# A change to a kernel

A Trainium2 kernel in raw Bass. Each change is traced through the code before it is run; then its result is given, and at the end why.

## The inputs

From the reference program:

~~~python
kernel_name = 'mk_flamingo_gated_d4_seqx_r8_47ca67'
~~~

The reference program's inputs, by name, type and shape:

~~~text
x: float32 [64, 64, 256]
ctx_2048: float32 [64, 64, 256]
_lenS2: int32 [64]
g_xattn: float32 [4]
g_ffn: float32 [4]
L0_ffn_router_weight: float32 [16, 256]
L0_ffn_router_bias: float32 [16]
L0_ffn_gate_up_proj: float32 [16, 256, 512]
L0_ffn_gate_up_proj_bias: float32 [16, 512]
L0_ffn_down_proj: float32 [16, 256, 256]
L0_ffn_down_proj_bias: float32 [16, 256]
L1_ffn_w_gate_up: float32 [1408, 256]
L1_ffn_w_down: float32 [256, 704]
L1_ffn_norm_weight: float32 [256]
L2_xattn_context_lens: int32 [1]
L2_xattn_Wq: float32 [256, 256]
L2_xattn_bq: float32 [256]
L2_xattn_gq: float32 [256]
L2_xattn_Wk: float32 [256, 256]
L2_xattn_bk: float32 [256]
L2_xattn_gk: float32 [256]
L2_xattn_Wv: float32 [256, 256]
L2_xattn_bv: float32 [256]
L2_xattn_Wk_img: float32 [256, 256]
L2_xattn_bk_img: float32 [256]
L2_xattn_gk_img: float32 [256]
L2_xattn_Wv_img: float32 [256, 256]
L2_xattn_bv_img: float32 [256]
L2_xattn_Wo: float32 [256, 256]
L2_xattn_bo: float32 [256]
L2_ffn_w_router: float32 [256, 128]
L2_ffn_w_gate: float32 [256, 1024]
L2_ffn_w_up: float32 [256, 1024]
L2_ffn_w_down: float32 [128, 256]
L2_ffn_amplitudes: float32 [128, 8, 2]
L2_ffn_expert_scale: float32 [128]
L2_ffn_shared_w_gate: float32 [256, 256]
L2_ffn_shared_w_up: float32 [256, 256]
L2_ffn_shared_w_down: float32 [256, 256]
L3_xattn_w_q: float32 [256, 256]
L3_xattn_b_q: float32 [256]
L3_xattn_w_k: float32 [256, 256]
L3_xattn_b_k: float32 [256]
L3_xattn_w_v: float32 [256, 256]
L3_xattn_b_v: float32 [256]
L3_xattn_w_k_img: float32 [256, 256]
L3_xattn_b_k_img: float32 [256]
L3_xattn_w_v_img: float32 [256, 256]
L3_xattn_b_v_img: float32 [256]
L3_xattn_w_o: float32 [256, 256]
L3_xattn_b_o: float32 [256]
L3_xattn_g_q: float32 [256]
L3_xattn_g_k: float32 [256]
L3_xattn_g_k_img: float32 [256]
L3_ffn_Wg: float32 [256, 8]
L3_ffn_w1: float32 [8, 256, 1024]
L3_ffn_w2: float32 [8, 1024, 256]
~~~

## The kernel

This version passes the check below. Parts that the changes do not touch are left out, as marked.

~~~python
from contextlib import ExitStack
import concourse.bass as bass
from concourse import mybir
F32 = mybir.dt.float32
BF16 = mybir.dt.bfloat16
U32 = mybir.dt.uint32
I32 = mybir.dt.int32
ALU = mybir.AluOpType
ACT = mybir.ActivationFunctionType
AX_X = mybir.AxisListType.X
P = 128
BATCH, SEQ, DIM = 64, 64, 256
TILES = BATCH * SEQ // P
KC = DIM // P
LN_EPS = 1e-5
PIECES = 3
# ... lines 17 to 47 left out
    def __init__(self, eng, sem, step=0, per=0, base=0):
        self.eng, self.sem, self.step, self.per, self.base, self.n = eng, sem, step, per, base, 0
# ... lines 50 to 57 left out
        self.nc, self.ctx, self.sems, self.used = nc, ctx, ExitStack(), []
        sb = self.sb
        self.xs = sb(ctx, "xs", [P, TILES, DIM], F32)
        self.ident = sb(ctx, "ident", [P, P], F32)
# ... lines 62 to 67 left out
    def sb(self, ctx, name, shape, dt):
        return ctx.enter_context(self.nc.sbuf_tensor(name, shape, dt))
    def ps(self, ctx, name, shape, dt=F32):
        return ctx.enter_context(self.nc.psum_tensor(name, shape, dt))
    def sem(self, name):
        handle = self.sems.enter_context(self.nc.semaphore(name))
        self.used.append(handle.num)
        return handle
# ... lines 76 to 88 left out
def phase_front(core, x, ctx_tiles, g_xattn, g_ffn, ctxT_dram, q_pieces, k_pieces, n_pieces, pairs):
# ... lines 90 to 98 left out
    turned, copied, ct_stored, w_turned, w_copied, w_stored = (core.sem("fr_" + k) for k in ("tu", "co", "cs", "wt", "wc", "ws"))
# ... lines 100 to 102 left out
    sel_made, squared, summed, rooted, clamped, inverted, n_turned, n_copied, spread, normed, n_hi, n_rest, n_mid, n_lo, n_stored = (
# ... lines 104 to 106 left out
    with ExitStack() as ctx:
        sb = core.sb
# ... lines 109 to 128 left out
        psN = core.ps(ctx, "fr_psN", [P, 4, 512])
        def group(g):
            return slice(g * G, (g + 1) * G)
        with nc.Block() as block:
# ... lines 133 to 247 left out
            def _(act):
# ... lines 249 to 288 left out
                for m in range(n_w):
                    act.wait_ge(w_turned, m + 1)
                    act.activation(wt[:, m, :, :], psN[:, m, :].rearrange("p (k o) -> p k o", k=KC), ACT.Copy).then_inc(w_copied, 1)
# ... lines 292 to 295 left out
            def _(dve):
# ... lines 297 to 305 left out
                def root(g):
# ... lines 307 to 309 left out
                    dve.reciprocal(nrm[:, :, :, :], nrm[:, :, :, :]).then_inc(inverted, 1)
# ... lines 311 to 351 left out
def zero_rows(core, rows):
    tiles = rows.rearrange("(t p) d -> p t d", p=P)
    n = T0 // ZERO_DMAS
    def issue(pool, t):
        for k in (t,) if t < TILES - 1 else range(t, ZERO_DMAS):
            pool.dma_start(tiles[:, k * n:(k + 1) * n, :],
                           core.zeros[:, :].rearrange("p (a d) -> p a d", a=1).broadcast_to([P, n, ROW])).then_inc(core.rows_zeroed, 16)
    return issue
def phase_norms(core, name, prefetch=None):
# ... lines 361 to 384 left out
def phase_project(core, name, E, result, weight_rows=None, weight_cols=None, bias=None, yT_all=None, squares=None):
# ... lines 386 to 389 left out
    with ExitStack() as ctx:
# ... lines 391 to 398 left out
        with nc.Block() as block:
            @block.sync
            def _(sp):
# ... lines 402 to 405 left out
                if bias is not None:
                    sp.dma_start(b[:, :], bias.rearrange("(a n) -> a n", a=1).broadcast_to([P, E])).then_inc(bias_loaded, 16)
# ... lines 408 to 440 left out
            def _(act):
                def step(s, v):
                    t, u = s + 1, (v + 1) % 2
                    if valid(t):
# ... lines 445 to 448 left out
                        act.activation(stage[:, u, :, :], psT[:, u, 0:KC * P].rearrange("p (k c) -> p k c", k=KC), ACT.Copy).then_inc(staged, 1)
# ... lines 450 to 480 left out
def phase_topk(core, name, E, K, lg_all, score_all, gate, kind, capacity=None):
    nc = core.nc
    T = TILES
    chain, found, exped, posed, ioted = (core.sem(name + n) for n in ("_ch", "_fd", "_ex", "_ps", "_io"))
    with ExitStack() as ctx:
# ... lines 486 to 490 left out
        den = core.sb(ctx, name + "_den", [P, 2, T], F32)
# ... lines 492 to 586 left out
HEADS, HD = 8, 8
# ... lines 588 to 592 left out
HALF = P // 2
def phase_split(core, name, src, pieces, l2norm):
# ... lines 595 to 598 left out
    chain, zready, p_ready, r_ready, squared, summed, rooted, inverted, turned, copied, spread, used = (
        core.sem(name + k) for k in ("_ch", "_z", "_p", "_r", "_sq", "_sm", "_rt", "_iv", "_tu", "_co", "_sp", "_us"))
# ... lines 601 to 604 left out
    with ExitStack() as ctx:
        z = core.sb(ctx, name + "_zz", [P, 2, G, DIM], F32)
        r = core.sb(ctx, name + "_rr", [P, 2, G, DIM], F32)
        parts = core.sb(ctx, name + "_parts", [P, 2, PIECES, G, DIM], BF16)
        if l2norm:
# ... lines 610 to 613 left out
            spread_sel = core.sb(ctx, name + "_sel", [P, G, H, HD], F32)
            psS = core.ps(ctx, name + "_psS", [P, 512])
            psT = core.ps(ctx, name + "_psT", [P, 512])
            psN = core.ps(ctx, name + "_psN", [P, G, DIM])
        with nc.Block() as block:
            @block.sync
            def _(sp):
# ... lines 621 to 627 left out
                for i in range(NG):
                    for piece in range(PIECES):
                        sp.wait_ge(p_ready, i * PIECES + (piece + 1))
                        sp.dma_start(pieces[i, :, :, piece].rearrange("b h d t c -> (b h) d (t c)"),
                                     parts[:, i % 2, piece, :, :].rearrange("p t c -> p (t c)")).then_inc(stored[i % 2], 16)
# ... lines 633 to 636 left out
            if l2norm:
                @block.gpsimd
                def _(pool):
# ... lines 640 to 642 left out
                    pool.affine_select(out=heads[:, :], in_=heads[:, :], compare_op=ALU.is_ge, fill=0.0, base=0,
                                       pattern=[[-HD, H]], channel_multiplier=1).then_inc(made, 1)
                    pool.affine_select(out=spread_sel[:, :, :, :], in_=spread_sel[:, :, :, :], compare_op=ALU.not_equal, fill=1.0, base=0,
                                       pattern=[[-H, G], [-1, H], [0, HD]], channel_multiplier=1).then_inc(made, 1)
                    pool.wait_ge(made, 4)
                    pool.affine_select(out=heads[:, :], in_=heads[:, :], compare_op=ALU.is_ge, fill=0.0, base=HD - 1,
                                       pattern=[[HD, H]], channel_multiplier=-1).then_inc(made, 1)
                @block.tensor
                def _(pe):
                    pe.wait_ge(made, 5)
                    @looped(pe, NG)
                    def _(i):
# ... lines 655 to 661 left out
                        pe.wait_ge(inverted, i + 1)
                        for k in range(KC):
                            ins = pe.transpose(psT[:, k * P:(k + 1) * P], nrm[:, k, :, :].rearrange("p g h -> p (g h)"), core.ident[:, :])
                        ins.then_inc(turned, 1)
                        pe.wait_ge(copied, i + 1)
                        wait_count(pe, used, i)
                        for g in range(G):
                            ins = pe.matmul(psN[:, g, :], spread_sel[:, g, :, :].rearrange("p h d -> p (h d)"), nrmT[:, :], start=True, stop=True)
                        ins.then_inc(spread, 1)
            @block.scalar
            def _(act):
                def split(i, k):
# ... lines 674 to 678 left out
                    act.activation(parts[:, i % 2, k, :, :], z[:, i % 2, :, :] if k == 0 else r[:, k - 1, :, :], ACT.Copy).then_inc(p_ready, 1)
                for i in range(-1, NG):
# ... lines 681 to 691 left out
                    if front:
                        act.wait_ge(turned, i + 2)
                        act.activation(nrmT[:, :], psT[:, 0:DIM], ACT.Copy).then_inc(copied, 1)
# ... lines 695 to 697 left out
            def _(dve):
                for i in range(-1, NG):
# ... lines 700 to 710 left out
                    if back:
                        dve.wait_ge(zready, i + 1)
                        dve.wait_ge(p_ready, i * PIECES + 1)
                        dve.tensor_tensor(r[:, 0, :, :], z[:, u, :, :], parts[:, u, 0, :, :], ALU.subtract).then_inc(r_ready, 1)
                    if ahead and l2norm:
# ... lines 716 to 718 left out
                        dve.reciprocal(nrm[:, :, :, :], nrm[:, :, :, :]).then_inc(inverted, 1)
                    if back:
                        dve.wait_ge(p_ready, i * PIECES + 2)
                        dve.wait_ge(r_ready, i * 2 + 1)
                        dve.tensor_tensor(r[:, 1, :, :], r[:, 0, :, :], parts[:, u, 1, :, :], ALU.subtract).then_inc(r_ready, 1)
                    if ahead and l2norm:
                        dve.wait_ge(spread, i + 2)
                        dve.wait_ge(zready, i + 2)
                        dve.tensor_tensor(z[:, nu, :, :], z[:, nu, :, :], psN[:, :, :], ALU.mult).then_inc(used, 1)
                        dve.wait_ge(used, i + 2)
def phase_context(core, ctx_tiles, ctxT_dram):
# ... lines 730 to 732 left out
    turned, copied, stored = (core.sem("cx_" + k) for k in ("turned", "copied", "stored"))
    with ExitStack() as ctx:
# ... lines 735 to 737 left out
        with nc.Block() as block:
            @block.sync
            def _(sp):
                for g in range(TILES // G):
                    sp.dma_start(cx[:, g * G:(g + 1) * G, :], ctx_tiles[g * G:(g + 1) * G].rearrange("t p c -> p t c")).then_inc(loaded[g], 16)
                for g in range(TILES // G):
                    tiles = slice(g * G, (g + 1) * G)
# ... lines 745 to 749 left out
            def _(pe):
                for t in range(TILES):
# ... lines 752 to 755 left out
                    for k in range(KC):
                        ins = pe.transpose(psT[:, t % 8, k * P:(k + 1) * P], cx[:, t, k * P:(k + 1) * P], core.ident[:, :])
                    ins.then_inc(turned, 1)
            @block.vector
            def _(dve):
                for t in range(TILES):
                    dve.wait_ge(turned, t + 1)
                    dve.tensor_copy(ct[:, t, :, :], psT[:, t % 8, 0:KC * P].rearrange("p (k c) -> p k c", k=KC)).then_inc(copied, 1)
def phase_attend(core, name, q_pieces, k_pieces, ctxT_dram, gate, scale, with_max, beside=None, prelude=None):
# ... lines 765 to 770 stand in the diff
    V = HD + 1
    LOADS = 4 * len(RUNS)
    S_BANKS = 3 if with_max else 6
    EXP_BUFS = 2 * HEADS if with_max else HEADS + HEADS // 2
    qk_loaded = [core.sem(f"{n}_ql{m}") for m in range(BUFS)]
    ct_loaded = [core.sem(f"{n}_vl{m}") for m in range(2)]
# ... lines 777 to 784 stand in the diff
        qa = core.sb(ctx, n + "_qa", [P, BUFS, HEADS, SLOT_TILES, DIM], BF16)
        ka = core.sb(ctx, n + "_ka", [P, BUFS, HEADS, SLOT_TILES, DIM], BF16)
# ... lines 787 to 796 stand in the diff
        psS = core.ps(ctx, n + "_psS", [P, S_BANKS, 512])
        psV = core.ps(ctx, n + "_psV", [P, 2, DIM])
        psN = None if with_max else core.ps(ctx, n + "_psN", [P, 2, DIM])
        def rows(b, count):
            return slice(HALF * b, HALF * b + count)
        def at_tile(operand, partitions, t, h, columns=slice(0, DIM)):
            return operand[partitions, t // SLOT_TILES % BUFS, h, t % SLOT_TILES, columns]
        def item(t, h):
            if t == 0:
                return h
            return t * (HEADS + 1) - 1 + h + (1 if h >= 2 else 0)
        def turn_item(t):
# ... lines 809 to 814 stand in the diff
            return t * 8 + 4 * b + 2 * g + 1
        def probs(t, h):
            return (t * HEADS + h) % EXP_BUFS
        with nc.Block() as block:
            @block.gpsimd
            def _(pool):
                pool.memset(vt[:, :, :, :, :, :], 0.0).then_inc(made, 1)
                pool.memset(pick[:, :, :, :, :], 0.0).then_inc(made, 1)
                pool.wait_ge(made, 2)
                for g in range(2):
                    pool.memset(vt[:, :, :, g, :, V * g + HD], 1.0).then_inc(made, 1)
                pool.affine_select(out=pick[:, 0, :, :, :], in_=pick[:, 0, :, :, :], compare_op=ALU.not_equal, fill=1.0, base=0,
                                   pattern=[[-V, 2], [-32, 4], [-1, HD]], channel_multiplier=1).then_inc(made, 1)
                pool.affine_select(out=pick[:, 1, :, :, :], in_=pick[:, 1, :, :, :], compare_op=ALU.not_equal, fill=1.0, base=-HD,
                                   pattern=[[-V, 2], [-32, 4], [0, HD]], channel_multiplier=1).then_inc(made, 1)
                pool.wait_ge(made, 6)
                def lay_values(t):
                    i = t // 2
                    pool.wait_ge(ct_loaded[i % 2], 16 * (i // 2 + 1))
                    if t >= 4:
                        pool.wait_ge(pv_done, lump(t - 4, 1, 1) + 1)
                    for g in range(2):
# ... lines 837 to 856 stand in the diff
                pool.wait_ge(added, TILES)
            def load(eng, operand, s):
                m = s % BUFS
                if operand == "k" and s < BUFS:
                    eng.wait_ge(ones_set, s + 1)
                g, first = SLOT_TILES * s // GROUP, SLOT_TILES * s % GROUP
                dst, src = (qa, q_pieces) if operand == "q" else (ka, k_pieces)
                for b in range(2):
                    at = HALF * b
                    for run in RUNS:
                        run_pieces = slice(0, run) if operand == "q" else slice(PIECES - run, PIECES)
                        eng.dma_start(dst[at:at + HD * run, m, :, :, :].rearrange("r h t c -> r h (t c)"),
                                      src[g, b, :, run_pieces, :, first:first + SLOT_TILES].rearrange("h i d t c -> (i d) h (t c)")).then_inc(qk_loaded[m], 16)
                        at += HD * run
            @block.sync
            def _(sp):
# ... lines 873 to 875 left out
                        sp.wait_ge(v_laid, 2 * (2 * (i - 2) + 2))
                    sp.dma_start(ctl[:, i % 2, :, :, :, :, :].rearrange("p t k g h d -> p t (k g h d)"),
                                 ctxT_dram[2 * i:2 * i + 2].rearrange("t p c -> p t c")).then_inc(ct_loaded[i % 2], 16)
                def shift(t):
                    sp.wait_ge(shift_ready, t + 1)
# ... lines 881 to 888 stand in the diff
                load_values(1)
                load(sp, "k", 1)
                if with_max:
                    shift(0)
                load(sp, "q", 2)
                load(sp, "k", 2)
                for t in range(TILES):
                    if with_max and t + 1 < TILES:
                        shift(t + 1)
                    s = t // 2 + 3
                    if s < NS:
                        if s >= BUFS:
                            last = SLOT_TILES * (s - BUFS) + SLOT_TILES - 1
                            for b in range(2):
                                sp.wait_ge(st_done[b], HEADS * (last + 1))
# ... lines 904 to 909 left out
            def _(pe):
                def scores(t, h):
                    k = item(t, h)
                    if h == 0 and t % SLOT_TILES == 0:
                        s = t // SLOT_TILES
# ... lines 915 to 920 stand in the diff
                                            at_tile(ka, rows(b, ROWS), t, h), start=True, stop=True, tile_position=(HALF * b, 0))
                            if f == 1:
                                ins.then_inc(s_done[b], 1)
# ... lines 924 to 930 stand in the diff
                    first = unit(t, h, 0)
                    if first + 2 > S_BANKS:
                        pe.wait_ge(exp_done, first + 2 - S_BANKS)
                    for k in range(KC):
                        for b in range(2):
                            ins = pe.matmul(psS[:, (first + b) % S_BANKS, k * DIM:(k + 1) * DIM], at_tile(ka, rows(b, KR), t, h, slice(k * P, (k + 1) * P)),
                                            at_tile(qa, rows(b, KR), t, h), start=True, stop=True, tile_position=(HALF * b, 0))
                            if k == KC - 1:
                                ins.then_inc(st_done[b], 1)
                def values(t, part):
                    b, g, k = part // 4, part // 2 % 2, part % 2
                    if part == 0:
                        pe.wait_ge(v_laid, 2 * t + 2)
                        if t >= 1:
                            pe.wait_ge(out_done, t)
                    pe.wait_ge(exp_done, unit(t, 4 * g + 3, b) + 1)
                    for q in range(4):
                        ins = pe.matmul(psV[32 * q:32 * q + 2 * V, b, :], vt[:, t % 4, 2 * k + b, g, q, :], pt[:, probs(t, 4 * g + q), b, k, :],
                                        start=(g == 0 and k == 0), stop=(g == 1 and k == KC - 1), tile_position=(0, 32 * q))
# ... lines 950 to 972 stand in the diff
                pe.wait_ge(gated, 1)
                if with_max:
                    for h in range(HEADS):
                        scores(0, h)
                    scores(1, 0)
                    scores(1, 1)
                    turn_and_gather(-1)
                    for h in range(2, HEADS):
                        scores(1, h)
                for t in range(TILES):
                    for h in range(HEADS):
                        scores_t(t, h)
                        if t and with_max:
                            for part in ((), (0,), (1,), (2,), (3,), (4,), (5,), (6, 7))[h]:
                                values(t - 1, part)
                        if t and not with_max and 1 <= h <= 4:
                            values(t - 1, 2 * h - 2)
                            values(t - 1, 2 * h - 1)
                        if with_max:
                            if t + LEAD < TILES:
                                scores(t + LEAD, h)
                            if h == 1:
                                turn_and_gather(t)
# ... lines 996 to 1010 stand in the diff
                def copy_out(t):
                    act.wait_ge(pv_done, lump(t, 1, 1) + 1)
# ... lines 1013 to 1018 stand in the diff
                        act.wait_ge(pv_done, lump(before // HEADS, b, before % HEADS // 4) + 1)
                for t in range(TILES):
                    for h in range(HEADS):
                        if with_max:
                            for b in range(2):
                                act.wait_ge(st_done[b], HEADS * t + h + 1)
                                probs_free(t, h, b)
                                act.activation(pt[:, probs(t, h), b, :, :], psS[:, unit(t, h, b) % S_BANKS, :].rearrange("p (k c) -> p k c", k=KC),
                                               ACT.Exp, scale=scale).then_inc(exp_done, 1)
                        else:
                            for b in range(2):
                                act.wait_ge(st_done[b], HEADS * t + h + 1)
                            probs_free(t, h, 1)
# ... lines 1032 to 1041 stand in the diff
                    k = item(t, h)
                    for b in range(2):
# ... lines 1044 to 1072 stand in the diff
                dve.memset(psV[:, :, :], 0.0).then_inc(cleared, 1)
                dve.wait_ge(made, 6)
                dve.tensor_scalar(pick[:, 0, :, :, :], pick[:, 0, :, :, :], gate, None, ALU.mult).then_inc(gated, 1)
                if with_max:
                    for h in range(HEADS):
# ... lines 1078 to 1084 stand in the diff
                        for h in range(HEADS):
# ... lines 1086 to 1094 stand in the diff
                        if t >= 2:
# ... lines 1096 to 1102 stand in the diff
                        if prelude is not None and t in (26, 28):
                            prelude.sum_weights(dve, (t - 26) // 2)
                    if prelude is not None:
                        for t in range(TILES - prelude.LAG, TILES):
                            dve.wait_ge(added, t + 1)
                            prelude.survey(dve, t)
def phase_turn_weights(core, name, pairs):
    nc = core.nc
    n = len(pairs)
    loaded, turned, copied, stored = (core.sem(name + k) for k in ("_l", "_t", "_c", "_s"))
    with ExitStack() as ctx:
# ... lines 1114 to 1116 left out
        with nc.Block() as block:
# ... lines 1118 to 1126 left out
            def _(pe):
                pe.wait_ge(loaded, 16 * n)
                for m in range(n):
                    for k in range(KC):
                        for o in range(KC):
                            ins = pe.transpose(ps[:, m, k * DIM + o * P:k * DIM + (o + 1) * P], w[:, m, o, k * P:(k + 1) * P], core.ident[:, :])
                    ins.then_inc(turned, 1)
            @block.scalar
            def _(act):
                for m in range(n):
                    act.wait_ge(turned, m + 1)
                    act.activation(wt[:, m, :, :], ps[:, m, :].rearrange("p (k o) -> p k o", k=KC), ACT.Copy).then_inc(copied, 1)
CH = 16
# ... lines 1140 to 1142 left out
class KeysValues:
# ... lines 1144 to 1146 left out
    def __init__(self, core, ctx, name, room_a, room_b, ctxT_dram, weights, kbd_dram, vbd_dram):
        n = self.name = name
        self.core, self.ctxT, self.weights = core, ctxT_dram, weights
# ... lines 1150 to 1170 left out
        self.normed, self.turned, self.keys_laid, self.values_laid = (core.sem(n + k) for k in ("_nm", "_tu", "_kl", "_vl"))
# ... lines 1172 to 1178 left out
    def sync_start(self, sp):
        for layer, (wk, wv, bk, bv, gk, gq) in enumerate(self.weights):
            for m, (ww, bb) in enumerate(((wk, bk), (wv, bv))):
                sp.dma_start(self.w[:, layer, :, m * DIM:(m + 1) * DIM], ww.rearrange("(k p) o -> p k o", p=P)).then_inc(self.w_loaded, 16)
                sp.dma_start(self.b[:, layer, m * DIM:(m + 1) * DIM], bb.rearrange("(a n) -> a n", a=1).broadcast_to([P, DIM])).then_inc(self.w_loaded, 16)
            sp.dma_start(self.gain[:, layer, :], gk.rearrange("(a n) -> a n", a=1).broadcast_to([P, DIM])).then_inc(self.w_loaded, 16)
            sp.dma_start(self.query_gain[:, layer, :], gq.rearrange("(a n) -> a n", a=1).broadcast_to([P, DIM])).then_inc(self.w_loaded, 16)
# ... lines 1186 to 1227 left out
    def tensor(self, pe):
# ... lines 1229 to 1236 left out
        def turn(i):
# ... lines 1238 to 1241 left out
            for k in range(KC):
                ins = pe.transpose(self.psT[:, u, k * P:(k + 1) * P], self.kn[:, u, k * P:(k + 1) * P], self.core.ident[:, :])
            ins.then_inc(self.turned, 1)
# ... lines 1245 to 1284 left out
    def norm(self, dve, i):
        layer, u = i // TILES, i % 2
        dve.wait_ge(self.powed, i + 1)
        if i >= 2:
            dve.wait_ge(self.turned, i - 1)
        dve.scalar_tensor_tensor(out=self.kn[:, u, :], in0=self.kv[:, i % 4, 0:DIM], scalar=self.rms[:, i:i + 1], in1=self.gain[:, layer, :],
                                 op0=ALU.mult, op1=ALU.mult).then_inc(self.normed, 1)
    def lay(self, dve, i):
        u = i % 2
        dve.wait_ge(self.turned, i + 1)
# ... lines 1295 to 1319 left out
def phase_cross(core, name, kbd_dram, vbd_dram, wq, bq, wo, bo, gate, prefetch=None):
# ... lines 1321 to 1326 left out
    q_done, q_ready, q_squared, q_added, q_summed, sum_copied, q_based, q_rooted, ones_made = (
        core.sem(n + k) for k in ("qd", "qr", "qs", "qa", "qu", "uc", "qb", "qo", "om"))
    s_done = [core.sem(f"{n}sd{r}") for r in range(2)]
    maxed, shifted, exped, p_turned, p_copied, pv_done, inverted, o_ready = (
        core.sem(n + k) for k in ("mx", "sf", "ex", "pt", "pc", "pv", "iv", "or"))
    o_turned, o_copied, out_done, added = (core.sem(n + k) for k in ("ot", "oc", "od", "ad"))
    k_loaded = [core.sem(f"{n}kl{m}") for m in range(NK)]
    v_loaded = [core.sem(f"{n}vl{m}") for m in range(NK)]
    with ExitStack() as ctx:
        sb, ps = core.sb, core.ps
# ... lines 1337 to 1355 left out
        mx = sb(ctx, n + "mx_sb", [P, CH], F32)
# ... lines 1357 to 1368 left out
        with nc.Block() as block:
            @block.sync
            def _(sp):
# ... lines 1372 to 1374 left out
                sp.dma_start(bias_out[:, :], bo.rearrange("(a n) -> a n", a=1).broadcast_to([P, DIM])).then_inc(w_loaded, 16)
# ... lines 1376 to 1420 left out
            def _(pe):
# ... lines 1422 to 1431 left out
                def project(t):
# ... lines 1433 to 1438 left out
                    if t >= 7:
                        pe.wait_ge(added, t - 6)
# ... lines 1441 to 1499 left out
                def project_out(t):
# ... lines 1501 to 1503 left out
                    if t:
                        pe.wait_ge(added, t)
                    for k in range(KC):
                        ins = pe.matmul(psQ[:, 1, :], oT[:, u, k, :], wos[:, k, :], start=(k == 0), stop=(k == KC - 1))
                    ins.then_inc(out_done, 1)
# ... lines 1509 to 1526 left out
            def _(act):
                for s in range(-4, TILES + 3):
                    t = s + 4
                    if ok(t):
# ... lines 1531 to 1533 left out
                        act.activation(yT[:, t % 2, :, :], psT[:, 0, :].rearrange("p (k c) -> p k c", k=KC), ACT.Copy).then_inc(y_copied, 1)
                    t = s
                    if ok(t):
                        if t >= 2:
                            act.wait_ge(pv_done, t - 1)
                        for r in range(2):
                            act.wait_ge(p_turned, 2 * t + r + 1)
                            act.activation(pT[:, t % 2, 4 * r:4 * r + 4, :], psP[:, r, :, :], ACT.Copy).then_inc(p_copied, 1)
# ... lines 1542 to 1553 left out
                    if ok(t):
                        act.wait_ge(q_summed, t + 1)
                        act.activation(square[:, t:t + 1], psT[:, 1, 0:1], ACT.Copy).then_inc(sum_copied, 1)
                    t = s - 2
                    if ok(t):
                        act.wait_ge(o_turned, t + 1)
                        if t >= 2:
                            act.wait_ge(out_done, t - 1)
                        act.activation(oT[:, t % 2, :, :], psU[:, 0:DIM].rearrange("p (k c) -> p k c", k=KC), ACT.Copy).then_inc(o_copied, 1)
            @block.vector
            def _(dve):
                dve.wait_ge(w_loaded, 16 * 5)
                dve.tensor_scalar(bias_out[:, :], bias_out[:, :], gate, None, ALU.mult).then_inc(bias_scaled, 1)
                for s in range(-6, TILES + 4):
# ... lines 1568 to 1570 left out
                    if ok(s - 4):
                        t = s - 4
                        dve.wait_ge(out_done, t + 1)
# ... lines 1574 to 1623 left out
        self.core, self.gate_up_dram, self.down_dram, self.norm_dram = core, gate_up, down, norm_weight
# ... lines 1625 to 1660 left out
def phase_bit(core, prelude, gate):
    nc = core.nc
    n = "bt_"
    G, RG, HALF = 4, 2 * F1 // P, F1 // 2
# ... lines 1665 to 1668 left out
    gu_done, relued, squared, u_read, maxed, sm_step, scaled, out_ready, h_scaled, quantised, q_turned, q_copied, down_done, added = (
        core.sem(n + k) for k in ("gu", "re", "sq", "ur", "mx", "ss", "sc", "or", "hs", "qu", "qt", "qc", "dd", "ad"))
    with ExitStack() as ctx:
        sb, ps = core.sb, core.ps
# ... lines 1673 to 1713 left out
        with nc.Block() as block:
# ... lines 1715 to 1748 left out
            def _(pe):
                pe.wait_ge(made, 2)
                pe.matmul(psD[:, 0:2], ones[:, :], prelude.part[:, :], start=True, stop=True).then_inc(total, 1)
                def turn_weights(i):
                    kind, lo, hi = W_BATCHES[i]
                    bank = bank_of[i % 2]
# ... lines 1755 to 1967 left out
    K, I = 8, 128
# ... lines 1969 to 1980 left out
def phase_basis_ffn(core, wg, wu, ws, wd, loaded, w_router, amplitudes, expert_scale, gate):
    nc = core.nc
    K, I, E, TOP = 8, 128, 128, 4
# ... lines 1984 to 1986 left out
    routed, lg_ready, topped, negated, indexed, numbers, exped, den_ready, inverted, weighted, picked, score_ready = (
        core.sem(n + k) for k in ("ro", "lg", "tp", "ng", "ix", "nm", "ex", "dn", "iv", "wt", "pk", "sr"))
    small_done, small_copied, c_done, c_ready = (core.sem(n + k) for k in ("sm", "smc", "cd", "cr"))
    g_done, u_done, s_done, g_tanhed, s_tanhed, glued, s_glued, shared, m_turned, m_copied, down_done, added, basised, mixing, mixed = (
        core.sem(n + k) for k in ("g", "u", "s", "gt", "st", "gl", "sg", "sh", "mt", "mc", "d", "a", "bb", "mi", "mx"))
    with ExitStack() as ctx:
        sb, ps = core.sb, core.ps
# ... lines 1994 to 2011 left out
        den = sb(ctx, n + "den", [P, 2, 4], F32)
# ... lines 2013 to 2298 left out
def phase_slots(core, name, E, K, lg_all, weight, slot, gate, capacity=None, expert_of=None):
    nc = core.nc
    T = TILES
# ... lines 2302 to 2304 left out
    with ExitStack() as ctx:
        sb = core.sb
# ... lines 2307 to 2311 left out
        den = sb(ctx, name + "_den", [P, 2, T], F32)
# ... lines 2313 to 2319 left out
        before = sb(ctx, name + "_before", [P, P], F32)
# ... lines 2321 to 2414 left out
def phase_scatter(core, name, K, slot, rows_in, limit, mark, prefetch, pairs=None, late=None):
# ... lines 2416 to 2485 left out
def phase_route_scatter(core, w_router, weight, rows_in, limit, mark, gate, prefetch):
# ... lines 2487 to 2495 left out
    with ExitStack() as ctx:
        sb = core.sb
        wr = sb(ctx, n + "wr", [P, KC, E], F32)
        before = sb(ctx, n + "before", [P, P], F32)
# ... lines 2500 to 2512 left out
        den = sb(ctx, n + "den", [P, 2, G], F32)
# ... lines 2514 to 2517 left out
        rank = sb(ctx, n + "rank", [P, G, K], F32)
# ... lines 2519 to 2710 left out
        self.core, self.K, self.tiles, self.mark, self.rows_out = core, K, tiles, mark, rows_out
# ... lines 2712 to 2747 left out
def phase_combine(core, name, K, weight, rows_out, out=None):
    nc = core.nc
    BUFS, GROUP = 4, 4
    added, done, stats_done, aggr_done, powed, stored = (core.sem(name + k) for k in ("_a", "_d", "_st", "_ag", "_pw", "_so"))
# ... lines 2752 to 2800 left out
def phase_combine_split(core, name, K, weight, rows_out, q_pieces):
# ... lines 2802 to 2805 left out
    BUFS = 2 * G
    got = [core.sem(f"{name}_g{u}") for u in range(BUFS)]
    made, weighed, paired, summed, added, stats_done, aggr_done, eps_done, powed = (
        core.sem(name + k) for k in ("_mk", "_wg", "_pa", "_su", "_ad", "_st", "_ag", "_ep", "_pw"))
    z_ready, squared, head_summed, rooted, clamped, inverted, n_turned, n_copied, spread, normed = (
        core.sem(name + k) for k in ("_z", "_sq", "_hs", "_ro", "_cl", "_iv", "_nt", "_nc", "_sp", "_no"))
    hi, rest, mid, lo = (core.sem(name + k) for k in ("_hi", "_re", "_mi", "_lo"))
    stored = [core.sem(f"{name}_so{u}") for u in range(2)]
    tiles = rows_out[0:TILES * P * K, :].rearrange("(t p k) d -> t p k d", p=P, k=K)
    with ExitStack() as ctx:
        sb = core.sb
# ... lines 2817 to 2821 left out
        parts = sb(ctx, name + "_parts", [P, 2, PIECES, G, DIM], BF16)
# ... lines 2823 to 2828 left out
        psN = core.ps(ctx, name + "_psN", [P, G, DIM])
# ... lines 2830 to 3035 left out
        sb, ps = core.sb, core.ps
# ... lines 3037 to 3185 left out
        sb, ps = core.sb, core.ps
# ... lines 3187 to 3302 left out
def flamingo_decoder(nc, a, out):
# ... lines 3304 to 3308 left out
    turned = [dram(f"turned{k}", [DIM, DIM]) for k in range(4)]
# ... lines 3310 to 3317 left out
        core = Core(nc, ctx)
# ... lines 3319 to 3393 left out
~~~

## The check

Each version is built for the chip and then run in the instruction-level simulator with its race detector on. The run must end, and the outputs must be finite and agree with the reference within bounds. A version can fail by a data race, a semaphore race, a deadlock, NaN or inf, wrong values, a read of memory that it has not written, or a refusal by the build. The simulator fills memory that was never written with NaN and refuses most reads of bytes that still belong to an earlier tile.

## Change 1, to the kernel above

~~~diff
--- before.py
+++ after.py
@@ -765,6 +765,7 @@
     nc = core.nc
     n = name
     SLOT_TILES, BUFS, LEAD = 2, 4, 2
+    SCALE_LAG = LEAD + 1
     SHIFT = ROWS
     KR = ROWS + 2 if with_max else ROWS
     PAIR = 2 * HEADS
@@ -777,8 +778,8 @@
     s_done = [core.sem(f"{n}_sd{b}") for b in range(2)]
     st_done = [core.sem(f"{n}_st{b}") for b in range(2)]
     shift_loaded = [core.sem(f"{n}_sl{m}") for m in range(2)]
-    turned, ring_read, shift_ready, hi_done = (
-        core.sem(n + k) for k in ("_tu", "_rr", "_sr", "_hi"))
+    turned, ring_read, shift_ready, hi_done, widened, numer_copied = (
+        core.sem(n + k) for k in ("_tu", "_rr", "_sr", "_hi", "_wi", "_nc"))
     exp_done, pv_done, out_done, gathered, v_laid, made, cleared, gated, inverted, scaled, added, ones_set = (
         core.sem(n + k) for k in ("_ex", "_pv", "_ov", "_ga", "_la", "_mk", "_cl", "_gt", "_iv", "_sc", "_ad", "_on"))
     with ExitStack() as ctx:
@@ -787,10 +788,12 @@
         ctl = core.sb(ctx, n + "_ctl", [P, 2, 2, 2 * KC, 2, 4, HD], F32)
         vt = core.sb(ctx, n + "_vt", [P, 4, 2 * KC, 2, 4, 2 * V], F32)
         pt = core.sb(ctx, n + "_pt", [P, EXP_BUFS, 2, KC, DIM], F32)
-        mx = core.sb(ctx, n + "_mx_sb", [P, 2, 2, HEADS, 2], F32)
-        sh = core.sb(ctx, n + "_sh_sb", [PAIR, 2, 2, DIM], BF16)
+        mx = core.sb(ctx, n + "_mx_sb", [P, 2, 2, 2, HEADS], F32)
+        sh = core.sb(ctx, n + "_sh_sb", [2 * PAIR, 2, 2, P], BF16)
         ov = core.sb(ctx, n + "_ov_sb", [P, 2, 2, DIM], F32)
-        rec = core.sb(ctx, n + "_rec", [P, 2, DIM], F32)
+        rec = core.sb(ctx, n + "_rec", [P, 2, 2, KC, HEADS] if with_max else [P, 2, DIM], F32)
+        numer = core.sb(ctx, n + "_numer", [P, 2, DIM], F32) if with_max else None
+        wide = core.sb(ctx, n + "_wide", [P, 2, 2, KC, HEADS, HD], F32) if with_max else None
         res = core.sb(ctx, n + "_res", [P, 2, DIM], F32)
         pick = core.sb(ctx, n + "_pick", [P, 2, 2, 4, HD], F32)
         psM = core.ps(ctx, n + "_psM", [P, 2, 2, 512]) if with_max else None
@@ -809,6 +812,8 @@
             if t + LEAD < TILES:
                 return item(t + LEAD, 1) + 1
             return item(TILES - 1, HEADS - 1) + 1 + t + LEAD - TILES
+        def copies_before(k):
+            return sum(1 for t in range(LEAD, TILES + LEAD) if turn_item(t) <= k)
         def unit(t, h, b):
             return t * PAIR + 2 * h + b
         def lump(t, b, g):
@@ -837,20 +842,30 @@
                         pool.tensor_copy(vt[:, t % 4, :, g, :, V * g:V * g + HD], ctl[:, i % 2, t % 2, :, g, :, :]).then_inc(v_laid, 1)
                 def add_tile(t):
                     if with_max:
-                        pool.wait_ge(ring_read, turn_item(t + LEAD) + 1)
+                        pool.wait_ge(ring_read, turn_item(t + SCALE_LAG) + 1)
                     else:
                         pool.wait_ge(scaled, t + 1)
                     pool.tensor_tensor(core.xs[:, t, :], core.xs[:, t, :], res[:, t % 2, :], ALU.add).then_inc(added, 1)
+                def widen(t):
+                    pool.wait_ge(inverted, t + 1)
+                    if t >= 2:
+                        pool.wait_ge(turned, t - 2 + SCALE_LAG + 2)
+                    pool.tensor_copy(wide[:, t % 2, :, :, :, :].rearrange("p b k h d -> p (b k h) d"),
+                                     rec[:, t % 2, :, :, :].rearrange("p b k (h d) -> p (b k h) d", d=1).broadcast_to([P, 2 * KC * HEADS, HD])).then_inc(widened, 1)
                 for t in range(TILES):
                     lay_values(t)
                     if beside is not None:
                         beside(pool, t)
                     if t >= 4:
                         add_tile(t - 4)
+                    if with_max and t >= SCALE_LAG:
+                        widen(t - SCALE_LAG)
                     if prelude is not None and t >= 11 and t % 4 == 3:
                         prelude.root(pool, (t - 11) // 4)
                 for t in range(TILES - 4, TILES):
                     add_tile(t)
+                    if with_max and t + 1 < TILES:
+                        widen(t + 1)
                 if prelude is not None:
                     prelude.root(pool, 6)
                     prelude.root(pool, 7)
@@ -881,8 +896,10 @@
                     for b in range(2):
                         for s in range(2):
                             row = HALF * b + SHIFT + s
-                            sp.dma_start(at_tile(qa, slice(row, row + 1), t, slice(0, HEADS)),
-                                         sh[HEADS * b:HEADS * (b + 1), t % 2, s, :]).then_inc(shift_loaded[t % 2], 16)
+                            for f in range(2):
+                                rank = PAIR * f + HEADS * b
+                                sp.dma_start(at_tile(qa, slice(row, row + 1), t, slice(0, HEADS), slice(f * P, (f + 1) * P)),
+                                             sh[rank:rank + HEADS, t % 2, s, :]).then_inc(shift_loaded[t % 2], 16)
                 load(sp, "q", 0)
                 load_values(0)
                 load(sp, "q", 1)
@@ -915,6 +932,8 @@
                         pe.wait_ge(qk_loaded[s % BUFS], 16 * LOADS * (s // BUFS + 1))
                     if k >= 2:
                         pe.wait_ge(ring_read, k - 1)
+                    if copies_before(k - 2):
+                        pe.wait_ge(numer_copied, copies_before(k - 2))
                     for f in range(2):
                         for b in range(2):
                             ins = pe.matmul(psM[:, k % 2, b, f * DIM:(f + 1) * DIM], at_tile(qa, rows(b, ROWS), t, h, slice(f * P, (f + 1) * P)),
@@ -924,7 +943,7 @@
                 def scores_t(t, h):
                     if h == 0:
                         if with_max:
-                            pe.wait_ge(shift_loaded[t % 2], 64 * (t // 2 + 1))
+                            pe.wait_ge(shift_loaded[t % 2], 128 * (t // 2 + 1))
                         elif t % SLOT_TILES == 0:
                             s = t // SLOT_TILES
                             pe.wait_ge(qk_loaded[s % BUFS], 16 * LOADS * (s // BUFS + 1))
@@ -950,23 +969,42 @@
                     ins.then_inc(pv_done, 1)
                 def turn_max(t, bank):
                     pe.wait_ge(ring_read, item(t, HEADS - 1) + 1)
-                    for f in range(2):
-                        ins = pe.transpose(bank[0:PAIR, f * P:(f + 1) * P], mx[:, t % 2, :, :, f].rearrange("p b h -> p (b h)"), core.ident[:, :])
-                    return ins
-                def gather(t, out):
+                    return pe.transpose(bank[0:2 * PAIR, 0:P], mx[:, t % 2, :, :, :].rearrange("p f b h -> p (f b h)"), core.ident[:, :])
+                def gather(t, out, parts):
                     pe.wait_ge(out_done, t + 1)
-                    for d in range(2):
+                    for d in range(parts):
                         for b in range(2):
                             ins = pe.matmul(out[HALF * b:HALF * b + HALF, d * DIM:(d + 1) * DIM], pick[:, d, :, :, :].rearrange("p g q d -> p (g q d)"),
                                             ov[:, t % 2, b, :], start=True, stop=True, tile_position=(0, HALF * b))
                     return ins
+                def turn_sums(t, out):
+                    pe.wait_ge(out_done, t + 1)
+                    for b in range(2):
+                        for k in range(KC):
+                            u = (b * KC + k) * HEADS
+                            ins = pe.matmul(out[:, u:u + HEADS], ov[:, t % 2, b, k * P:(k + 1) * P],
+                                            pick[:, 1, :, :, 0].rearrange("p g q -> p (g q)"), start=True, stop=True)
+                    return ins
+                def spread_inverses(t, out):
+                    pe.wait_ge(widened, t + 1)
+                    for b in range(2):
+                        for k in range(KC):
+                            ins = pe.matmul(out[HALF * b:HALF * b + HALF, k * P:(k + 1) * P],
+                                            wide[:, t % 2, b, k, :, :].rearrange("p h d -> p (h d)"),
+                                            core.ident[:, :], start=True, stop=True, tile_position=(0, HALF * b))
+                    return ins
                 def turn_and_gather(t):
                     k = turn_item(t)
                     pe.wait_ge(ring_read, k - 1)
+                    if copies_before(k - 2):
+                        pe.wait_ge(numer_copied, copies_before(k - 2))
                     if t + 1 < TILES:
                         ins = turn_max(t + 1, psM[:, k % 2, 0, :])
-                    if 0 <= t - LEAD:
-                        ins = gather(t - LEAD, psM[:, k % 2, 1, :])
+                    if 0 <= t - LEAD < TILES:
+                        turn_sums(t - LEAD, psM[:, k % 2, 0, P:])
+                        ins = gather(t - LEAD, psM[:, k % 2, 1, :], 1)
+                    if 0 <= t - SCALE_LAG:
+                        ins = spread_inverses(t - SCALE_LAG, psM[:, k % 2, 0, DIM:])
                     ins.then_inc(turned, 1)
                 pe.wait_ge(made, 6)
                 pe.wait_ge(cleared, 1)
@@ -996,15 +1034,15 @@
                         elif t and h == 7:
                             if t >= 2:
                                 pe.wait_ge(scaled, t - 1)
-                            gather(t - 1, psN[:, :, :].rearrange("p d c -> p (d c)")).then_inc(gathered, 1)
+                            gather(t - 1, psN[:, :, :].rearrange("p d c -> p (d c)"), 2).then_inc(gathered, 1)
                 for part in range(HEADS):
                     values(TILES - 1, part)
                 if with_max:
-                    turn_and_gather(TILES)
-                    turn_and_gather(TILES + 1)
+                    for t in range(TILES, TILES + SCALE_LAG):
+                        turn_and_gather(t)
                 else:
                     pe.wait_ge(scaled, TILES - 1)
-                    gather(TILES - 1, psN[:, :, :].rearrange("p d c -> p (d c)")).then_inc(gathered, 1)
+                    gather(TILES - 1, psN[:, :, :].rearrange("p d c -> p (d c)"), 2).then_inc(gathered, 1)
             @block.scalar
             def _(act):
                 load(act, "k", 0)
@@ -1013,6 +1051,11 @@
                     if t >= 2:
                         act.wait_ge(turned, t - 2 + LEAD + 2)
                     act.activation(ov[:, t % 2, :, :], psV[:, :, :], ACT.Copy).then_inc(out_done, 1)
+                def copy_numer(t):
+                    act.wait_ge(turned, t + LEAD + 2)
+                    if t >= 2:
+                        act.wait_ge(ring_read, turn_item(t - 2 + SCALE_LAG) + 1)
+                    act.activation(numer[:, t % 2, :], psM[:, turn_item(t + LEAD) % 2, 1, 0:DIM], ACT.Copy).then_inc(numer_copied, 1)
                 def probs_free(t, h, b):
                     before = t * HEADS + h - EXP_BUFS
                     if before >= 0:
@@ -1032,10 +1075,14 @@
                             first = unit(t, h, 0) % S_BANKS
                             act.activation(pt[:, probs(t, h), :, :, :], psS[:, first:first + 2, :].rearrange("p b (k c) -> p b k c", k=KC),
                                            ACT.Exp, scale=scale).then_inc(exp_done, 2)
+                        if with_max and t >= LEAD and h == 2:
+                            copy_numer(t - LEAD)
                         if with_max and t and h == HEADS - 1:
                             copy_out(t - 1)
                 if with_max:
                     copy_out(TILES - 1)
+                    copy_numer(TILES - 2)
+                    copy_numer(TILES - 1)
             @block.vector
             def _(dve):
                 def maxima(t, h):
@@ -1044,29 +1091,40 @@
                         dve.wait_ge(s_done[b], HEADS * t + h + 1)
                     if h == 0 and t >= 2:
                         dve.wait_ge(turned, t - 1)
-                    dve.tensor_reduce(mx[:, t % 2, :, h, :], psM[:, k % 2, :, :].rearrange("p b (f c) -> p b f c", f=2), AX_X, ALU.max).then_inc(ring_read, 1)
+                    dve.tensor_reduce(mx[:, t % 2, :, :, h], psM[:, k % 2, :, :].rearrange("p b (f c) -> p f b c", f=2), AX_X, ALU.max).then_inc(ring_read, 1)
                 def shifts(t, bank):
                     if t >= 2:
-                        dve.wait_ge(shift_loaded[t % 2], 64 * (t // 2))
-                    dve.tensor_scalar(sh[:, t % 2, 0, :], bank[0:PAIR, 0:DIM], -1.0, None, ALU.mult).then_inc(hi_done, 1)
+                        dve.wait_ge(shift_loaded[t % 2], 128 * (t // 2))
+                    dve.tensor_scalar(sh[:, t % 2, 0, :], bank[0:2 * PAIR, 0:P], -1.0, None, ALU.mult).then_inc(hi_done, 1)
                     dve.wait_ge(hi_done, t + 1)
-                    dve.scalar_tensor_tensor(out=sh[:, t % 2, 1, :], in0=bank[0:PAIR, 0:DIM], scalar=-1.0,
+                    dve.scalar_tensor_tensor(out=sh[:, t % 2, 1, :], in0=bank[0:2 * PAIR, 0:P], scalar=-1.0,
                                              in1=sh[:, t % 2, 0, :], op0=ALU.mult, op1=ALU.subtract).then_inc(shift_ready, 1)
-                def divide(t, num, den, done):
+                def divide(t):
                     if t >= 2:
                         dve.wait_ge(added, t - 1)
-                    dve.reciprocal(rec[:, t % 2, :], den).then_inc(inverted, 1)
+                    dve.reciprocal(rec[:, t % 2, :], psN[:, 1, :]).then_inc(inverted, 1)
                     dve.wait_ge(inverted, t + 1)
-                    dve.tensor_tensor(res[:, t % 2, :], num, rec[:, t % 2, :], ALU.mult).then_inc(done, 1)
-                def shift_and_divide(t):
-                    k = turn_item(t)
+                    dve.tensor_tensor(res[:, t % 2, :], psN[:, 0, :], rec[:, t % 2, :], ALU.mult).then_inc(scaled, 1)
+                def shift_and_scale(t):
+                    bank = psM[:, turn_item(t) % 2, :, :]
                     dve.wait_ge(turned, t + 2)
                     if t + 1 < TILES:
-                        shifts(t + 1, psM[:, k % 2, 0, :])
-                    if 0 <= t - LEAD:
-                        divide(t - LEAD, psM[:, k % 2, 1, 0:DIM], psM[:, k % 2, 1, DIM:2 * DIM], ring_read)
+                        shifts(t + 1, bank[:, 0, :])
+                    if 0 <= t - LEAD < TILES:
+                        if t - LEAD >= 2:
+                            dve.wait_ge(widened, t - LEAD - 1)
+                        dve.reciprocal(rec[:, (t - LEAD) % 2, :, :, :],
+                                       bank[:, 0, P:P + 2 * KC * HEADS].rearrange("p (b k h) -> p b k h", b=2, k=KC)).then_inc(inverted, 1)
+                    u = t - SCALE_LAG
+                    if u >= 0:
+                        if u >= 2:
+                            dve.wait_ge(added, u - 1)
+                        dve.wait_ge(numer_copied, u + 1)
+                        dve.tensor_tensor(res[:, u % 2, :], numer[:, u % 2, :], bank[:, 0, DIM:2 * DIM], ALU.mult).then_inc(ring_read, 1)
                     else:
                         dve.wait_ge(shift_ready, t + 2)
+                        if t - LEAD >= 0:
+                            dve.wait_ge(inverted, t - LEAD + 1)
                         dve.sem_inc(ring_read, 1)
                 for m in range(BUFS):
                     dve.memset(ka[:, m, :, :, :], 1.0).then_inc(ones_set, 1)
@@ -1078,7 +1136,7 @@
                         maxima(0, h)
                     maxima(1, 0)
                     maxima(1, 1)
-                    shift_and_divide(-1)
+                    shift_and_scale(-1)
                     for h in range(2, HEADS):
                         maxima(1, h)
                     for t in range(TILES):
@@ -1086,9 +1144,9 @@
                             if t + LEAD < TILES:
                                 maxima(t + LEAD, h)
                             if h == 1:
-                                shift_and_divide(t)
-                    shift_and_divide(TILES)
-                    shift_and_divide(TILES + 1)
+                                shift_and_scale(t)
+                    for t in range(TILES, TILES + SCALE_LAG):
+                        shift_and_scale(t)
                 else:
                     for t in range(TILES):
                         dve.wait_ge(pv_done, lump(t, 1, 1) + 1)
@@ -1096,7 +1154,7 @@
                             dve.wait_ge(gathered, t - 1)
                         dve.tensor_copy(ov[:, t % 2, :, :], psV[:, :, :]).then_inc(out_done, 1)
                         dve.wait_ge(gathered, t + 1)
-                        divide(t, psN[:, 0, :], psN[:, 1, :], scaled)
+                        divide(t)
                         if prelude is not None and t >= prelude.LAG:
                             dve.wait_ge(added, t - prelude.LAG + 1)
                             prelude.survey(dve, t - prelude.LAG)
~~~

### Trace

1. Hunks in diff order.
- `SCALE_LAG = LEAD + 1` = 3, plus two semaphores, `widened` and `numer_copied`.
- Buffers: `mx` becomes [P,2,f,b,h], `sh` becomes [32,2,2,128], and `rec` becomes [P,2,2,KC,8] when `with_max`. `numer` and `wide` are new.
- `copies_before(k)` counts gathering turn items up to k.
- Pool: `add_tile` waits on a later ring item; `widen` is new.
- Sync: eight shift DMAs per tile instead of four. PE waits 128 per tile.
- PE: one 32-row transpose, `turn_sums`, `gather(..., 1)`, `spread_inverses`, and extra waits on `numer_copied`.
- ACT: `copy_numer`.
- DVE: `maxima` output order changes, `shift_and_scale` is new, and there is one more tail trip.
- The path without max keeps `divide` and `gather(..., 2)`.

2. Ring numbering. TILES = 32. `item(t, 1)` = 9t, so `turn_item(t)` = 9t+19 up to t=29 (280). `item(31, 7)` = 286, and turns 30..34 are 287..291. DVE adds one to `ring_read` per item: each `maxima`, then either the `tensor_tensor` or the `sem_inc`. After item k the count is k+1, 292 at the end. `add_tile(31)` waits for `turn_item(34) + 1` = 292, which is met exactly.

3. Maxima and shifts. The input is viewed as "p f b c", [P,2,2,256]; the output `mx[:, t % 2, :, :, h]` is [P,2,2]. The transpose gives rows 16f+8b+h by 128 queries, and `sh` has 32 rows of 128. The DMA takes `rank = PAIR * f + HEADS * b`, eight rows, to columns f*128. f=1, b=1 gives rows 24..31, in range. Eight DMAs of 16 make 128, matching both `128 * (t // 2 + 1)` on PE and `128 * (t // 2)` on DVE. At t=2 DVE waits for 128, which is tile 0's full count.

4. Layout inside item k's pair of banks. Bank 0 holds columns 0..127 maxima, 128..159 sums (u = 0, 8, 16, 24), and 256..511 spread inverses. Bank 1 holds columns 0..255 numerators. Could one `start=True` destroy another result? The Trainium skill on PSUM says `first_mm` clears bits, not data. Every matmul here is a group of one, so nothing accumulates across the clears.

5. Values. `turn_sums` has lhsT `ov[:, t % 2, b, k * P:(k + 1) * P]` [128,128] and rhs `pick[:, 1, :, :, 0]`, eight columns at step 8. The ones sit at partition V*g+32*q+HD, the sum row of head 4g+q. The output is query by head. `wide` repeats it over d. With `ident` as rhs the product puts `wide[c, hd]` at row 64b+hd, column k*128+c. That is the row and column order of `gather`. `pick[:, 1]` is never multiplied by the gate, so denominators stay unscaled. All 128 rows of columns 128..159 are written before `reciprocal` reads them.

6. Bank sharing between engines. After `turned` reaches t+2, ACT reads bank 1 in `copy_numer(t-2)` while DVE reads only bank 0. The next PE write to the pair is item k+2, which waits for `ring_read` ≥ k+1 and `copies_before(k)`. For t=2, k=37: item 39 waits for `copies_before(37)` = 1, so copy 0 is done. For t=10, k=109, item 111 waits for 9 copies, numbers 0..8. `turn_and_gather` carries the same wait. No overlap of PE with ACT in bank 1 remains.

7. Is bank 0 freed before all DVE reads end? With u<0 the `sem_inc` is a sequencer operation, but `shift_ready` t+2 and, at t=2, `inverted` 1 are waited first. With u≥0 the increment rides on the `tensor_tensor`, behind the shift operations and the reciprocal on the same queue. The Trainium skill says VectorE is strict FIFO and drains its pipe after each operation; these are reads finishing ahead of a later completion. No same-engine value is read unfenced: `rec` goes to Pool, and `hi_done` is still waited.

8. Reuse of the two-slot buffers.
- `rec`: `reciprocal` for tile v waits for `widened` ≥ v-1, so widen(v-2) is finished.
- `wide`: widen(v) waits for `turned` ≥ v+3, which is turn v+1, the turn that spread v-2.
- `numer`: copy v waits for `ring_read` past turn v+1, where u = v-2 was consumed.
- `res`: product u waits for `added` ≥ u-1, that is add u-2.
- `ov`: copy_out(v) waits for `turned` ≥ v+2, turn v, which gathered and summed v-2.

9. Middle trip for deadlock, t=10. PE at h=1 enters turn 10: it needs `out_done` 9 (copy_out(8), ACT tile 9) and `widened` 8 (widen(7)). Pool trip 10 runs `lay_values(10)` (`pv_done` of tile 6), add_tile(6) (`ring_read` past turn 9), then widen(7) (`inverted` 8 from turn 9, `turned` 10 from turn 8). All precede turn 10. ACT at (10, 2) waits for `turned` 12, turn 10, already issued at h=1. PE at h=3 needs nine copies; ACT gets there after the exps of h=2, whose `st_done` exists and whose probability slots were freed by tile 8. DVE in turn 10 needs copy 7, which ACT made in tile 9.

10. Does Pool's new place in the chain meet Sync? Turn t now needs `lay_values(t)`, hence its `ct_loaded`, while Sync's `shift(t + 1)` needs turn t. The calls to `load_values` past 1 are in lines 904 to 909, left out. The printed wait `2 * (2 * (i - 2) + 2)` asks only for tile 2i-3 laid, which Pool reaches without turn 2i. No printed line forms a cycle.

11. Tail. Pool's main loop ends with widen(28); then add 28, widen 29, add 29, widen 30, add 30, widen 31, add 31. Add 28 needs turn 31, which needs `widened` 29: present. Turn 32 needs widen 29, whose inverse 29 comes from turn 31. Turn 33 needs copy_out(31), `turned` 33, from turn 31. Turn 34 needs `copies_before(289)` = 31, copy 30, which waits for turn 32. Copy 31 waits for turn 33 and `ring_read` 290, turn 32. DVE's last product needs copy 31. Every link points backwards.

12. Legality. Pool touches only `rec` and `wide`, both SBUF. The product has one PSUM input. `spread_inverses` uses column tiles 0 and 64 with 64 columns, as `gather` does. The new rearrange splits (h d) with d=1 and merges contiguous b, k, h. SBUF grows by 2048+2048-1792-1024 = 1280 bytes per partition; the total cannot be formed. PSUM stays at 4+3+1 = 8 banks. Without max, `rec` keeps [P,2,DIM], and `divide` reads `psN` as before.

13. Weighing. No fault was met. The riskiest new access is ACT's read of bank 1 in `copy_numer`, which `ring_read` no longer covers; `pe.wait_ge(numer_copied, copies_before(k - 2))` closes it in both writers. Residual doubt lies in the unseen value-load schedule and the space total. The forecast is that the version passes.

Verdict before the run: it passes the check (chance of passing: 85 in 100).

### Result

The version passed the check. It also gave the right result on a Trainium2 chip.

## Why change 1 passed

A near version failed with a data race:

~~~text
PsumBankConflict: PSUM bank conflict (core 0): Activation READ(a0_psM) and the earlier DVE READ(a0_psM) both use PSUM bank 1, partitions 0-31, and nothing orders them: the earlier instruction is DVE instruction #193 and engine Activation is only synchronized with DVE instructions through #188.
Prior Instruction I-8202 : DVE TensorTensor wait:S[a0_nc]>=1 out=[dt.float32@a0_res_set:[[512, 128], [1, 256]]] in=[dt.float32@a0_numer_set:[[512, 128], [1, 256]], dt.float32@a0_psM_set+768:[[2048, 128], [1, 256]]] op=AluOpType.mult  update:S[a0_rr]++1
[cut]
~~~

From that version to this one (the hunks that bear on the fault; 3 others are left out):

~~~diff
--- before.py
+++ after.py
@@ -968,7 +970,5 @@
                 def turn_max(t, bank):
                     pe.wait_ge(ring_read, item(t, HEADS - 1) + 1)
-                    for f in range(2):
-                        ins = pe.transpose(bank[0:PAIR, f * P:(f + 1) * P], mx[:, t % 2, :, :, f].rearrange("p b h -> p (b h)"), core.ident[:, :])
-                    return ins
+                    return pe.transpose(bank[0:2 * PAIR, 0:P], mx[:, t % 2, :, :, :].rearrange("p f b h -> p (f b h)"), core.ident[:, :])
                 def gather(t, out, parts):
                     pe.wait_ge(out_done, t + 1)
@@ -1002,8 +1002,8 @@
                         ins = turn_max(t + 1, psM[:, k % 2, 0, :])
                     if 0 <= t - LEAD < TILES:
-                        turn_sums(t - LEAD, psM[:, k % 2, 0, DIM:])
+                        turn_sums(t - LEAD, psM[:, k % 2, 0, P:])
                         ins = gather(t - LEAD, psM[:, k % 2, 1, :], 1)
                     if 0 <= t - SCALE_LAG:
-                        ins = spread_inverses(t - SCALE_LAG, psM[:, k % 2, 1, DIM:])
+                        ins = spread_inverses(t - SCALE_LAG, psM[:, k % 2, 0, DIM:])
                     ins.then_inc(turned, 1)
                 pe.wait_ge(made, 6)
@@ -1092,11 +1092,11 @@
                     if h == 0 and t >= 2:
                         dve.wait_ge(turned, t - 1)
-                    dve.tensor_reduce(mx[:, t % 2, :, h, :], psM[:, k % 2, :, :].rearrange("p b (f c) -> p b f c", f=2), AX_X, ALU.max).then_inc(ring_read, 1)
+                    dve.tensor_reduce(mx[:, t % 2, :, :, h], psM[:, k % 2, :, :].rearrange("p b (f c) -> p f b c", f=2), AX_X, ALU.max).then_inc(ring_read, 1)
                 def shifts(t, bank):
                     if t >= 2:
-                        dve.wait_ge(shift_loaded[t % 2], 64 * (t // 2))
-                    dve.tensor_scalar(sh[:, t % 2, 0, :], bank[0:PAIR, 0:DIM], -1.0, None, ALU.mult).then_inc(hi_done, 1)
+                        dve.wait_ge(shift_loaded[t % 2], 128 * (t // 2))
+                    dve.tensor_scalar(sh[:, t % 2, 0, :], bank[0:2 * PAIR, 0:P], -1.0, None, ALU.mult).then_inc(hi_done, 1)
                     dve.wait_ge(hi_done, t + 1)
-                    dve.scalar_tensor_tensor(out=sh[:, t % 2, 1, :], in0=bank[0:PAIR, 0:DIM], scalar=-1.0,
+                    dve.scalar_tensor_tensor(out=sh[:, t % 2, 1, :], in0=bank[0:2 * PAIR, 0:P], scalar=-1.0,
                                              in1=sh[:, t % 2, 0, :], op0=ALU.mult, op1=ALU.subtract).then_inc(shift_ready, 1)
                 def divide(t):
@@ -1115,5 +1115,5 @@
                             dve.wait_ge(widened, t - LEAD - 1)
                         dve.reciprocal(rec[:, (t - LEAD) % 2, :, :, :],
-                                       bank[:, 0, DIM:DIM + 2 * KC * HEADS].rearrange("p (b k h) -> p b k h", b=2, k=KC)).then_inc(inverted, 1)
+                                       bank[:, 0, P:P + 2 * KC * HEADS].rearrange("p (b k h) -> p b k h", b=2, k=KC)).then_inc(inverted, 1)
                     u = t - SCALE_LAG
                     if u >= 0:
@@ -1121,5 +1121,5 @@
                             dve.wait_ge(added, u - 1)
                         dve.wait_ge(numer_copied, u + 1)
-                        dve.tensor_tensor(res[:, u % 2, :], numer[:, u % 2, :], bank[:, 1, DIM:2 * DIM], ALU.mult).then_inc(ring_read, 1)
+                        dve.tensor_tensor(res[:, u % 2, :], numer[:, u % 2, :], bank[:, 0, DIM:2 * DIM], ALU.mult).then_inc(ring_read, 1)
                     else:
                         dve.wait_ge(shift_ready, t + 2)
~~~

The easiest place to break is the pair of banks that a turn fills. Once `turned` arrives, ACT runs `copy_numer` on bank 1 while DVE runs `shift_and_scale`, and no wait orders those two reads of the same turn. What keeps them apart is placement: `spread_inverses(t - SCALE_LAG, psM[:, k % 2, 0, DIM:])`, read back through `bank[:, 0, DIM:2 * DIM]`. DVE then reads only bank 0 and ACT only bank 1.

The near version had the inverses in bank 1. Its message names the DVE multiply that waits for `a0_nc` >= 1, so u = 0 at turn 3. `turn_item(3)` is 46, an even item, and offset 768 is bank 1, column 256. The Activation instruction is cut; it is likely `copy_numer(1)`, which waits for `turned` 5, the same turn.

The message shows two unordered reads on one bank and quadrant, and the PSUM skill page gives the rule: two engines on one bank and quadrant at once collide, reads against reads included, even at disjoint columns.

Room in bank 0 came from one 32-row transpose, with maxima in columns 0 to 127 and sums in 128 to 159. Later PE writes to the pair are held by `numer_copied`. The near version was not run on a chip.

The trace in hindsight. Step 6 decided it: ACT reads bank 1 "while DVE reads only bank 0", and both PE writers wait for the copies. Recounted: item 39 waits for 1 copy, item 111 for 9; `turn_item(34)` is 291, `ring_read` ends at 292; SBUF grows by 1280 bytes. Step 13 ranked the PE wait as the closing line; the near version shows that the bank choice matters just as much. Step 10 rested on left-out value loads and step 12 left the space total open; the pass settles both for the simulator, and the chip gave the right result.

To carry over. When a change gives a second engine a read from PSUM that another engine reads in the same turn, list the banks each one touches: without a wait between them they need different banks or quadrants, even for two reads of disjoint columns.
